# A change to a kernel

A Trainium2 kernel in raw Bass. Each change is traced through the code before it is run; then its result is given, and at the end why.

## The inputs

From the reference program:

~~~python
kernel_name = 'mk_adaln_ffn_d1_seqx_r4_e41378'
_drawn_inputs = setup_inputs
def setup_inputs(seed: int=0):
    np.random.seed(seed)
    _w = jnp.asarray
    def _rec_inputs():
        import jax
        import jax.numpy as jnp
        _rk = jax.random.key(seed)
        x = -7.109e-05 + 0.9999 * jax.random.normal(jax.random.fold_in(_rk, 1), (128, 64, 1024), jnp.float32)
        _lenS = 64 - jax.random.randint(jax.random.fold_in(_rk, 7), (128,), 0, max(1, 64 // 4) + 1, jnp.int32)
        _lenS2 = 64 - jax.random.randint(jax.random.fold_in(_rk, 8), (128,), 0, max(1, 64 // 4) + 1, jnp.int32)
        itok_B_0_15 = jax.random.randint(jax.random.fold_in(_rk, 11), (128,), 0, 16, jnp.int32)
        return (x, itok_B_0_15)
    x, itok_B_0_15 = _rec_inputs()
    def _L0_cond_setup():
        import jax, jax.numpy as jnp
        import numpy as np
        NUM_CONDITIONS = 16
        IN_CH = 64
        OUT_CH = 64
        B = 64
        T = 1024
        key = jax.random.key(seed)
        k_x, k_w, k_c = jax.random.split(key, 3)
        x = jax.random.normal(k_x, (B, IN_CH, T), dtype=jnp.float32)
        bound = float(np.sqrt(6.0 / IN_CH))
        weights = jax.random.uniform(k_w, (NUM_CONDITIONS, IN_CH, OUT_CH), dtype=jnp.float32, minval=-bound, maxval=bound)
        condition = jax.random.randint(k_c, (B,), 0, NUM_CONDITIONS, dtype=jnp.int64)
        return {'x': x, 'weights': weights, 'condition': condition}
    _L0_cond_all = _L0_cond_setup()
    _L0_cond_in = {k: v for k, v in _L0_cond_all.items() if k in ('weights',)}
    del _L0_cond_all
    def _L0_ffn_setup():
        import jax, jax.numpy as jnp
        import numpy as np
        FP8_MAX = 448.0
        EPS = 1e-12
        key = jax.random.key(seed)
        k1, k2 = jax.random.split(key)
        x = jax.random.normal(k1, (4, 512, 1024), dtype=jnp.float32)
        weight = jax.random.normal(k2, (1024, 1024), dtype=jnp.float32) * 0.02
        bias = jnp.zeros((1024,), dtype=jnp.float32)
        return {'x': x, 'weight': weight, 'bias': bias}
    _L0_ffn_all = _L0_ffn_setup()
    _L0_ffn_in = {k: v for k, v in _L0_ffn_all.items() if k in ('weight', 'bias')}
    del _L0_ffn_all
    return {'x': x, 'itok_B_0_15': itok_B_0_15, 'L0_cond_weights': _L0_cond_in['weights'], 'L0_ffn_weight': _L0_ffn_in['weight'], 'L0_ffn_bias': _L0_ffn_in['bias']}
def setup_inputs(seed=0):
    import zlib
    import numpy as np
    out = dict(_drawn_inputs(seed))
    spreads = {'L0_ffn_bias': (0.0, 0.1)}
    factors = {}
    for name, (base, spread) in spreads.items():
        noise = np.random.default_rng([zlib.crc32(name.encode()), seed]).standard_normal(out[name].shape)
        drawn = base * np.exp(spread * noise) if base else spread * noise
        out[name] = jnp.asarray(drawn.astype(out[name].dtype))
    for name, factor in factors.items():
        out[name] = (out[name] * factor).astype(out[name].dtype)
    return out
~~~

## The kernel

This version passes the check below.

~~~python
import concourse.bass as bass
from concourse import mybir
from contextlib import ExitStack
F32 = mybir.dt.float32
F16 = mybir.dt.float16
I16 = mybir.dt.int16
I32 = mybir.dt.int32
ALU = mybir.AluOpType
ACT = mybir.ActivationFunctionType
AX_X = mybir.AxisListType.X
P = 128
BANK = 512
Q_MAX = 448.0
EPS = 1e-12
RING = 8
SELS = 4
SLOTS = 49
TRANSIT = 5
HOLD = 6
def adaln_ffn_kernel(nc: bass.Bass, x, x_half, cond, cond_w, ffn_wt, ffn_b, out):
    B, C, T = x.shape
    D = C
    NCOND = cond_w.shape[1] // D
    _, O = ffn_wt.shape
    PAIRS = B * C // P
    TC = T // P
    HALVES = O // BANK
    TURNS = PAIRS // RING
    GROUPS = PAIRS // SELS
    assert 2 * C == P and NCOND * D == T and T == 2 * BANK and O == HALVES * BANK and TC == 8 and PAIRS == 64
    x_rows = x.rearrange("b c t -> (b c) t")
    out_rows = out.rearrange("b c t -> (b c) t")
    LAST = PAIRS - RING
    PLACED = LAST - 1
    IN_PSUM = (PAIRS - 3, PAIRS - 2, PAIRS - 1)
    spilled = [13 + 8 * k // 3 for k in range(14)]
    flipped = list(range(4, 48, 8))
    kept = [p for p in range(PLACED) if p not in spilled and p not in flipped]
    N_SPILL = len(spilled)
    assert len(kept) + len(flipped) == SLOTS - RING and not set(spilled) & set(flipped)
    W_AT = SLOTS - TC
    W_SCALE_AT = 34
    W_GROUP = 9
    def w_max_at(c):
        return 14 + 2 * c
    def w_clip_at(c):
        return 38 + 2 * c
    def w_free_at(c):
        return 38 + 4 * (c // 2)
    def place_first():
        free = [(0, slot, None) for slot in range(RING, W_AT)]
        free += [(w_free_at(c), W_AT + c, PAIRS + c) for c in range(TC)]
        slot_of, before = {}, {}
        for p in range(PLACED):
            taken = min((f for f in free if f[0] <= p), key=lambda f: f[:2])
            free.remove(taken)
            slot_of[p], before[p] = taken[1:]
            if p in spilled:
                free.append((p + HOLD, taken[1], p))
        return slot_of, before
    slot_of, before = place_first()
    def x_slot(p):
        return SLOTS if p == PAIRS - 1 else p % RING
    def y_slot(p):
        return slot_of[p] if p < PLACED else p % RING
    N_X = 2
    AHEAD = 2
    CYCLE = 16
    CYCLE_AT = AHEAD + 1 + CYCLE
    order = [PAIRS - 3, PAIRS - 2, PLACED, PAIRS - 1] + list(range(PLACED + 1, PAIRS - len(IN_PSUM))) + kept + spilled
    for k, p in enumerate(flipped):
        order.insert(20 + 7 * k, p)
    flip_steps = [order.index(p) for p in flipped]
    emptied = [n for n in range(CYCLE_AT - 1, PAIRS) if order[n] in kept]
    back_at = [emptied[j * len(emptied) // N_SPILL] for j in range(N_SPILL)]
    FLIP_ROUND = 11
    FLIP_TURN = 8
    def rounds(n):
        return sum(k not in flip_steps for k in range(n + 1))
    in_x_q = [n for n in range(PAIRS) if n not in flip_steps and n != AHEAD]
    def y_before(n):
        return n if n == AHEAD else n - 1
    def result_before(n):
        return n - 3 if AHEAD < n <= AHEAD + 2 else n - CYCLE if n >= CYCLE_AT else None
    def x_slot2(n):
        if n < N_X:
            return x_slot(order[n])
        return y_slot2(y_before(n)) if result_before(n) is None else x_slot2(result_before(n))
    def y_slot2(n):
        return y_slot2(back_at[spilled.index(order[n])]) if order[n] in spilled else y_slot(order[n])
    def x_count(p):
        return p // RING + (p % RING > 0)
    LAST_PARTS = [slice(0, BANK), slice(BANK, BANK + BANK // 2), slice(BANK + BANK // 2, O)]
    FIRST_PIECES = [(0, 1), (1, 3), (3, TC)]
    with ExitStack() as ctx:
        def sb(name, shape, dt):
            return ctx.enter_context(nc.sbuf_tensor(name, shape, dt))
        def sem(name):
            return ctx.enter_context(nc.semaphore(name))
        slots = sb("slots", [P, SLOTS + 1, T], F32)
        w_qt = sb("w_qt", [P, TC, O], F16)
        w_sel = sb("w_sel", [P, SELS, P], F32)
        x_q = sb("x_q", [P, 2, T], I16)
        cond_in = sb("cond_in", [1, B], I32)
        w_max = sb("w_max", [P, TC], F32)
        y_max = sb("y_max", [P, PAIRS + 1], F32)
        part_max = sb("part_max", [P, 2], F32)
        all_max = sb("all_max", [P, 2], F32)
        scale = sb("scale", [P, 2], F32)
        scal = sb("scal", [P, 3], F32)
        y_dram = nc.dram_tensor("y_dram", [N_SPILL * P, T], F32)
        bias = slots[:, SLOTS, :]
        w_all = slots[:, SLOTS, :].rearrange("p (k d) -> p k d", k=NCOND)
        consts = x_q[:, :, :].rearrange("p b t -> p (b t)").bitcast(F32)
        ident = consts[:, 0:P]
        ones = consts[:, P:2 * P]
        cond_raw = consts[0:1, 2 * P:2 * P + B].bitcast(I32)
        x_q_ahead = w_sel[:, :, :].rearrange("p q d -> p (q d)").bitcast(I16)
        w_pair = consts[:, 3 * P:4 * P]
        def x_q_of(n):
            return x_q_ahead if n == AHEAD else x_q[:, in_x_q.index(n) % 2, :]
        def turned(k):
            return slots[:, y_slot2(flip_steps[k]), 0:BANK].bitcast(F16)
        def w_raw(c):
            return slots[:, W_AT + c, :]
        def w_int(c):
            return w_qt[:, c, :].bitcast(I16)
        ps_y = ctx.enter_context(nc.psum_tensor("ps_y", [P, 2, T], F32))
        ps_o = ctx.enter_context(nc.psum_tensor("ps_o", [P, 2, O], F32))
        last_quarter = ps_y[:, 0, 0:BANK // 2]
        max_rows = ps_o[:, 0, 0:P]
        unread = ps_o[:, 0, BANK:]
        def y_at(p):
            return ps_o[:, 1, :] if p == IN_PSUM[0] else ps_y[:, p % 2, :]
        s_cond = sem("cond_ready")
        s_wcond = sem("cond_w_loaded")
        s_wload = [sem(f"w_loaded{c}") for c in range(TC)]
        s_xload = [sem(f"x_loaded{r}") for r in range(RING)]
        s_spill = [sem(f"y_spilled{r}") for r in range(TRANSIT)]
        s_xback = [sem(f"x_loaded_again{r}") for r in range(RING)]
        s_yback = [sem(f"y_back{r}") for r in range(4)]
        s_stored = [sem(f"out_stored{r}") for r in range(RING)]
        s_zero = sem("consts_zeroed")
        s_ones = sem("ones_ready")
        s_const = sem("consts_ready")
        s_sel = sem("w_sel_ready")
        s_bias = sem("bias_loaded")
        s_chain = sem("dve_chain")
        s_part = sem("max_of_each_partition")
        s_rows = sem("max_in_all_rows")
        s_scal = sem("scales_ready")
        s_wint = sem("w_rounded")
        s_wclip = sem("w_clipped")
        s_round = sem("y_rounded")
        s_biased = sem("x_plus_bias_ready")
        s_xq = sem("x_q_ready")
        s_xhalf = {p: [sem(f"x{p}_loaded{h}") for h in range(2)] for p in (0, PAIRS - 1)}
        s_yfirst = sem("last_y_first_half_done")
        s_rfirst = sem("first_pieces_rounded")
        s_xqfirst = sem("first_pieces_of_x_q_ready")
        s_flround = sem("flipped_y_rounded")
        s_flclip = sem("flipped_y_clipped")
        s_turned = [sem(f"flipped_y_turned{k}") for k in range(len(flipped))]
        s_warm = sem("array_kept_busy")
        s_y = sem("y_done")
        s_yred = sem("y_reduced")
        s_ycopy = sem("y_copied")
        s_main = sem("product_done")
        s_fin = sem("out_ready")
        block = ctx.enter_context(nc.Block())
        @block.sync
        def _(sp):
            def load_x(p):
                if p in s_xhalf:
                    for h in range(2):
                        half_t = slice(h * BANK, (h + 1) * BANK)
                        sp.dma_start(slots[:, x_slot(p), half_t], x_rows[p * P:(p + 1) * P, half_t]
                                     ).then_inc(s_xhalf[p][h], 16)
                    return
                rows = x_half[flipped.index(p)] if p in flipped else x_rows[p * P:(p + 1) * P, :]
                sp.dma_start(slots[:, p % RING, :], rows).then_inc(s_xload[p % RING], 16)
            def spill(p):
                sp.wait_ge(s_ycopy, 2 + p + 1)
                j = spilled.index(p)
                sp.dma_start(y_dram[j * P:(j + 1) * P, :], slots[:, y_slot(p), :]).then_inc(s_spill[j % TRANSIT], 16)
            sp.dma_start(slots[:, SLOTS, :], cond_w).then_inc(s_wcond, 16)
            for p in range(RING):
                load_x(p)
            for p in range(LAST):
                sp.wait_ge(s_y, RING + p + 1)
                if p < PLACED:
                    load_x(p + RING)
                if p - 1 in spilled:
                    spill(p - 1)
                if p % 3 == 0 and p // 3 < TC:
                    c = p // 3
                    sp.dma_start(w_raw(c), ffn_wt[c * P:(c + 1) * P, :]).then_inc(s_wload[c], 16)
            def load_again(n):
                m = result_before(n)
                if m is None:
                    sp.wait_ge(s_round, rounds(y_before(n)))
                else:
                    sp.wait_ge(s_stored[m % RING], 16 * (m // RING + 1))
                sp.dma_start(slots[:, x_slot2(n), :], x_rows[order[n] * P:(order[n] + 1) * P, :]
                             ).then_inc(s_xback[n % RING], 16)
            def store(n):
                sp.wait_ge(s_fin, 2 + n + 1)
                sp.dma_start(out_rows[order[n] * P:(order[n] + 1) * P, :], slots[:, x_slot2(n), :]
                             ).then_inc(s_stored[n % RING], 16)
            def y_back(j):
                sp.wait_ge(s_round, rounds(back_at[j]))
                sp.dma_start(slots[:, y_slot2(back_at[j]), :], y_dram[j * P:(j + 1) * P, :]).then_inc(s_yback[j % 4], 16)
            sp.wait_ge(s_sel, PAIRS)
            load_x(PAIRS - 1)
            sp.wait_ge(s_y, RING + PAIRS)
            sp.dma_start(bias, ffn_b.rearrange("(a o) -> a o", a=1).broadcast_to([P, O])).then_inc(s_bias, 16)
            load_again(AHEAD)
            loaded = AHEAD + 1
            for n in range(PAIRS - 1):
                if n < AHEAD:
                    store(n)
                ahead = n + 3 if n + 3 < CYCLE_AT else n + 6
                while loaded <= min(ahead, PAIRS - 1):
                    load_again(loaded)
                    loaded += 1
                if n >= AHEAD:
                    store(n)
                if n in back_at:
                    y_back(back_at.index(n))
            for k, part in enumerate(LAST_PARTS):
                sp.wait_ge(s_fin, 2 + PAIRS + k)
                sp.dma_start(out_rows[order[PAIRS - 1] * P:(order[PAIRS - 1] + 1) * P, part],
                             slots[:, x_slot2(PAIRS - 1), part]).then_inc(s_stored[RING - 1], 16)
            for r in range(RING):
                sp.wait_ge(s_stored[r], 16 * (TURNS + (r == RING - 1) * (len(LAST_PARTS) - 1)))
        @block.gpsimd
        def _(pool):
            pool.memset(w_sel[:, :, :], 0.0).then_inc(s_zero, 1)
            pool.memset(ident, 0.0).then_inc(s_zero, 1)
            pool.wait_ge(s_zero, 2)
            pool.affine_select(out=ident, in_=ident, compare_op=ALU.not_equal, fill=1.0, base=0,
                               pattern=[[-1, P]], channel_multiplier=1).then_inc(s_const, 1)
            def select(group, first=False, flip=False, chunks=()):
                for q in range(SELS):
                    if q % 2 == 0:
                        _, idx = nc.values_load_multi_w_load_instructions(
                            cond_in[0:1, bass.ds((group * SELS + q) * 2, 4)], engines=[mybir.EngineType.Pool],
                            min_val=0, max_val=NCOND - 1,
                            skip_runtime_bounds_check_because="cond_in is clamped to the table's range")
                    if first and q == 0:
                        pool.wait_ge(s_wcond, 16)
                    pool.wait_ge(s_y, group * SELS + (RING - SELS + q + 1))
                    for h in range(2):
                        for g in range(2):
                            if g == h or (flip and q == 0):
                                rows, cols = slice(g * C, (g + 1) * C), slice(h * D, (h + 1) * D)
                                block_w = w_all[rows, bass.ds(idx[2 * (q % 2) + h], 1), :].rearrange("p a d -> p (a d)")
                                last = pool.tensor_copy(w_pair[rows, cols] if flip and q == 0 else w_sel[rows, q, cols],
                                                        block_w)
                    last.then_inc(s_sel, 1)
                    if chunks and q % 2 == 1:
                        pool.wait_ge(s_sel, group * SELS + q + 1)
                        round_w(chunks[q // 2])
                        pool.wait_ge(s_wint, 1 + chunks[q // 2] + 1)
            def round_w(c):
                pool.wait_ge(s_wint, 1 + c)
                pool.tensor_scalar(w_int(c), w_raw(c), scal[:, 0:1], 0.0, ALU.mult, ALU.add).then_inc(s_wint, 1)
            pool.wait_ge(s_const, 1)
            pool.wait_ge(s_cond, 17)
            select(0, first=True)
            with pool.Fori(0, (W_GROUP - 1) // 2) as two:
                select(two * 2 + 1, flip=True)
                select(two * 2 + 2)
            pool.sem_inc(s_wint, 1)
            pool.wait_ge(s_scal, 1)
            for k in range(TC // 2):
                group = W_GROUP + k
                select(group, flip=group * SELS in flipped, chunks=(2 * k, 2 * k + 1))
            with pool.Fori(W_GROUP + TC // 2, GROUPS) as group:
                select(group)
        @block.tensor
        def _(pe):
            pe.sem_inc(s_y, RING)
            pe.sem_inc(s_main, 2)
            def spread_max(col):
                pe.wait_ge(s_part, col + 1)
                pe.matmul(max_rows, part_max[:, col:col + 1].broadcast_to([P, P]), ident, start=True, stop=True
                          ).then_inc(s_rows, 1)
            def keep_busy(count):
                for _ in range(count):
                    last = pe.matmul(unread, w_qt[:, 0, 0:P], w_qt[:, 0, BANK:], start=True, stop=True)
                return last
            def y_of(p):
                pe.wait_ge(s_sel, p + 1)
                if p not in IN_PSUM:
                    pe.wait_ge(s_ycopy, p + 1)
                elif p > IN_PSUM[0]:
                    pe.wait_ge(s_ycopy, 2 + IN_PSUM[0])
                if p not in s_xhalf:
                    pe.wait_ge(s_xload[p % RING], 16 * x_count(p))
                if p in flipped:
                    for g in range(2):
                        for h in range(2):
                            rows, cols = slice(g * C, (g + 1) * C), slice(h * D, (h + 1) * D)
                            last = pe.matmul(y_at(p)[cols, g * BANK:(g + 1) * BANK], w_pair[rows, cols],
                                             slots[rows, p % RING, h * BANK:(h + 1) * BANK], start=True, stop=True,
                                             tile_position=(g * C, h * D))
                    last.then_inc(s_y, 1)
                    return
                for c in range(TC):
                    if p in s_xhalf and c % (TC // 2) == 0:
                        pe.wait_ge(s_xhalf[p][c // (TC // 2)], 16)
                    last = pe.matmul(y_at(p)[:, c * P:(c + 1) * P], slots[:, x_slot(p), c * P:(c + 1) * P],
                                     w_sel[:, p % SELS, :], start=True, stop=True)
                    if p == PAIRS - 1 and c == TC // 2 - 1:
                        last.then_inc(s_yfirst, 1)
                last.then_inc(s_y, 1)
            pe.wait_ge(s_ones, 1)
            for _ in range(10):
                pe.matmul(unread[:, 0:P], ones, ones, start=True, stop=True)
            pe.wait_ge(s_const, 1)
            for p in range(PAIRS - 1):
                if p == W_SCALE_AT:
                    spread_max(0)
                y_of(p)
            pe.wait_ge(s_wclip, TC)
            y_of(PAIRS - 1)
            keep_busy(5)
            spread_max(1)
            keep_busy(6).then_inc(s_warm, 1)
            def product_half(buf, n, c, weights):
                half_out = slice(n * BANK, (n + 1) * BANK)
                return pe.matmul(ps_o[:, buf, half_out], weights[:, c * P:(c + 1) * P].bitcast(F16),
                                 w_qt[:, c, half_out], start=(c == 0), stop=(c == TC - 1))
            def product_waits(n):
                pe.wait_ge(s_fin, n + 1)
                if n in flip_steps:
                    pe.wait_ge(s_turned[flip_steps.index(n)], 16)
                else:
                    pe.wait_ge(s_xq, rounds(n))
            def product(n):
                product_waits(n)
                weights = turned(flip_steps.index(n)) if n in flip_steps else x_q_of(n)
                for c in range(TC):
                    for half in range(HALVES):
                        last = product_half(n % 2, half, c, weights)
                last.then_inc(s_main, 1)
            pe.wait_ge(s_warm, 1)
            for c in range(TC):
                for k, (first, end) in enumerate(FIRST_PIECES):
                    if c == first and end < TC:
                        pe.wait_ge(s_xqfirst, k + 1)
                    if c == first and end == TC:
                        pe.wait_ge(s_xq, 1)
                for n in range(HALVES):
                    last = product_half(0, n, c, x_q_of(0))
            last.then_inc(s_main, 1)
            for n in range(1, PAIRS - 1):
                product(n)
            product_waits(PAIRS - 1)
            for c in range(TC):
                last = product_half(1, 0, c, x_q_of(PAIRS - 1))
            last.then_inc(s_main, 1)
            for part, bank in zip(LAST_PARTS[1:], (ps_o[:, 1, LAST_PARTS[1]], last_quarter)):
                for c in range(TC):
                    last = pe.matmul(bank, x_q_of(PAIRS - 1)[:, c * P:(c + 1) * P].bitcast(F16),
                                     w_qt[:, c, part], start=(c == 0), stop=(c == TC - 1))
                last.then_inc(s_main, 1)
        @block.scalar
        def _(act):
            act.dma_start(cond_raw, cond.rearrange("(a b) -> a b", a=1)).then_inc(s_cond, 16)
            act.sem_inc(s_ycopy, 2)
            for p in range(IN_PSUM[0]):
                slot = y_slot(p)
                gone = before.get(p)
                if gone in spilled:
                    j = spilled.index(gone)
                    act.wait_ge(s_spill[j % TRANSIT], 16 * (j // TRANSIT + 1))
                    act.wait_ge(s_yred, 2 + gone + 1)
                elif gone is not None:
                    act.wait_ge(s_wint, 1 + gone - PAIRS + 1)
                act.wait_ge(s_y, RING + p + 1)
                act.activation(slots[:, slot, :], ps_y[:, p % 2, :], ACT.Copy).then_inc(s_ycopy, 1)
            def round_y(n, y):
                if n in in_x_q[2:]:
                    act.wait_ge(s_main, 2 + in_x_q[in_x_q.index(n) - 2] + 1)
                act.activation(x_q_of(n), y, ACT.Copy, scale=scal[:, 1:2]).then_inc(s_round, 1)
            act.wait_ge(s_scal, 2)
            for n in range(PAIRS):
                if n == 0:
                    for first, end in FIRST_PIECES:
                        piece = slice(first * P, end * P)
                        act.activation(x_q[:, 0, piece], y_at(order[0])[:, piece], ACT.Copy, scale=scal[:, 1:2]
                                       ).then_inc(s_round if end == TC else s_rfirst, 1)
                elif order[n] in IN_PSUM:
                    round_y(n, y_at(order[n]))
                elif n not in flip_steps:
                    if order[n] in spilled:
                        j = spilled.index(order[n])
                        act.wait_ge(s_yback[j % 4], 16 * (j // 4 + 1))
                    round_y(n, slots[:, y_slot2(n), :])
                if n + FLIP_ROUND in flip_steps:
                    k = flip_steps.index(n + FLIP_ROUND)
                    if k == 0:
                        act.wait_ge(s_main, 2 + AHEAD + 1)
                    else:
                        act.wait_ge(s_turned[k - 1], 16)
                    act.activation(x_q_ahead, slots[:, y_slot2(flip_steps[k]), :], ACT.Copy, scale=scal[:, 1:2]
                                   ).then_inc(s_flround, 1)
                if n + FLIP_TURN in flip_steps:
                    k = flip_steps.index(n + FLIP_TURN)
                    act.wait_ge(s_flclip, k + 1)
                    act.dma_start_transpose(turned(k).rearrange("p (c q) -> p c q", c=TC), x_q_ahead.bitcast(F16)
                                            ).then_inc(s_turned[k], 16)
        @block.vector
        def _(dve):
            done = [0]
            def link(ins):
                done[0] += 1
                ins.then_inc(s_chain, 1)
                dve.wait_ge(s_chain, done[0])
            def scales(col):
                dve.wait_ge(s_rows, col + 1)
                link(dve.tensor_reduce(all_max[:, col:col + 1], max_rows, axis=AX_X, op=ALU.max))
                link(dve.tensor_scalar(scale[:, col:col + 1], all_max[:, col:col + 1], 1.0 / Q_MAX, EPS,
                                       ALU.mult, ALU.max))
                dve.reciprocal(scal[:, col:col + 1], scale[:, col:col + 1]).then_inc(s_scal, 1)
            dve.memset(ones, 1.0).then_inc(s_ones, 1)
            dve.sem_inc(s_yred, 2)
            dve.sem_inc(s_fin, 2)
            dve.wait_ge(s_cond, 16)
            dve.tensor_scalar(cond_in[:, :], cond_raw, 0.0, float(NCOND - 1), ALU.max, ALU.min).then_inc(s_cond, 1)
            def reduce_y(p, y):
                dve.tensor_reduce(y_max[:, p:p + 1], y, axis=AX_X, op=ALU.max, apply_absolute_value=True
                                  ).then_inc(s_yred, 1)
            for p in range(IN_PSUM[0]):
                dve.wait_ge(s_ycopy, 2 + p + 1)
                reduce_y(p, slots[:, y_slot(p), :])
                for c in range(TC):
                    if w_max_at(c) == p:
                        dve.wait_ge(s_wload[c], 16)
                        link(dve.tensor_reduce(w_max[:, c:c + 1], w_raw(c), axis=AX_X, op=ALU.max,
                                               apply_absolute_value=True))
                if p == w_max_at(TC):
                    dve.tensor_reduce(part_max[:, 0:1], w_max[:, :], axis=AX_X, op=ALU.max).then_inc(s_part, 1)
                if p == W_SCALE_AT - 1:
                    scales(0)
                for c in range(TC):
                    if w_clip_at(c) == p:
                        dve.wait_ge(s_wint, 1 + c + 1)
                        dve.tensor_scalar(w_qt[:, c, :], w_int(c), -Q_MAX, Q_MAX, ALU.max, ALU.min
                                          ).then_inc(s_wclip, 1)
            for p in IN_PSUM[:-1]:
                dve.wait_ge(s_y, RING + p + 1)
                reduce_y(p, y_at(p))
            p = IN_PSUM[-1]
            for h in range(2):
                if h == 0:
                    dve.wait_ge(s_yfirst, 1)
                else:
                    dve.wait_ge(s_y, RING + p + 1)
                dve.tensor_reduce(y_max[:, p + h:p + h + 1], y_at(p)[:, h * BANK:(h + 1) * BANK], axis=AX_X,
                                  op=ALU.max, apply_absolute_value=True).then_inc(s_yred, 1)
            dve.wait_ge(s_yred, 2 + PAIRS + 1)
            dve.tensor_reduce(part_max[:, 1:2], y_max[:, :], axis=AX_X, op=ALU.max).then_inc(s_part, 1)
            scales(1)
            dve.tensor_tensor(scal[:, 2:3], scale[:, 0:1], scale[:, 1:2], ALU.mult).then_inc(s_scal, 1)
            dve.wait_ge(s_scal, 3)
            def clip(n):
                dve.wait_ge(s_round, rounds(n))
                dve.tensor_scalar(x_q_of(n).bitcast(F16), x_q_of(n), -Q_MAX, Q_MAX, ALU.max, ALU.min
                                  ).then_inc(s_xq, 1)
            def add_bias(n):
                if n >= N_X:
                    dve.wait_ge(s_xback[n % RING], 16 * (n // RING + (n % RING >= N_X)))
                xn = slots[:, x_slot2(n), :]
                dve.tensor_tensor(xn, xn, bias, ALU.add).then_inc(s_biased, 1)
            def finish(n, part=slice(0, O), more=0, product=None):
                dve.wait_ge(s_main, n + 3 + more)
                dve.wait_ge(s_biased, n + 1)
                xn = slots[:, x_slot2(n), part]
                product = ps_o[:, n % 2, part] if product is None else product
                dve.scalar_tensor_tensor(xn, product, scal[:, 2:3], xn, ALU.mult, ALU.add).then_inc(s_fin, 1)
            for k, (first, end) in enumerate(FIRST_PIECES):
                piece = slice(first * P, end * P)
                if end == TC:
                    dve.wait_ge(s_round, 1)
                else:
                    dve.wait_ge(s_rfirst, k + 1)
                dve.tensor_scalar(x_q[:, 0, piece].bitcast(F16), x_q[:, 0, piece], -Q_MAX, Q_MAX, ALU.max, ALU.min
                                  ).then_inc(s_xq if end == TC else s_xqfirst, 1)
            clip(1)
            dve.wait_ge(s_bias, 16)
            add_bias(0)
            for n in range(PAIRS - 2):
                finish(n)
                if n + 2 not in flip_steps:
                    clip(n + 2)
                add_bias(n + 1)
                if n + FLIP_ROUND in flip_steps:
                    dve.wait_ge(s_flround, flip_steps.index(n + FLIP_ROUND) + 1)
                    dve.tensor_scalar(x_q_ahead.bitcast(F16), x_q_ahead, -Q_MAX, Q_MAX, ALU.max, ALU.min
                                      ).then_inc(s_flclip, 1)
            add_bias(PAIRS - 1)
            finish(PAIRS - 2)
            for k, part in enumerate(LAST_PARTS):
                finish(PAIRS - 1, part, k, last_quarter if k == 2 else None)
def kernel(x, itok_B_0_15, L0_cond_weights, L0_ffn_weight, L0_ffn_bias):
    import numpy as np
    import concourse.bacc as bacc
    from concourse.bass_utils import run_bass_kernel_spmd
    by_c = np.asarray(L0_cond_weights).transpose(1, 0, 2).reshape(L0_cond_weights.shape[1], -1)
    pairs = np.asarray(x).reshape(-1, 2, x.shape[1], 2, x.shape[2] // 2)[4:48:8]
    x_half = pairs.transpose(0, 3, 2, 1, 4).reshape(len(pairs), 2 * x.shape[1], x.shape[2])
    inputs = {"x": x, "x_half": x_half, "cond": itok_B_0_15, "cond_w": np.concatenate([by_c, by_c]),
              "ffn_wt": np.asarray(L0_ffn_weight).T, "ffn_b": L0_ffn_bias}
    nc = bacc.Bacc("TRN2", target_bir_lowering=False, num_devices=1, dynamic_dma_scratch_size=512)
    arrays, args = {}, []
    for name, a in inputs.items():
        a = np.ascontiguousarray(a)
        arrays[f"in_{name}"] = a
        args.append(nc.dram_tensor(f"in_{name}", a.shape, mybir.dt.from_np(a.dtype), kind="ExternalInput").ap())
    out = nc.dram_tensor("out", arrays["in_x"].shape, F32, kind="ExternalOutput").ap()
    adaln_ffn_kernel(nc, *args, out)
    result = run_bass_kernel_spmd(nc, [arrays], core_ids=[0])
    return result.results[0]["out"]
~~~

## The check

Each version is built for the chip and then run in the instruction-level simulator with its race detector on. The run must end, and the outputs must be finite and agree with the reference within bounds. A version can fail by a data race, a semaphore race, a deadlock, NaN or inf, wrong values, a read of memory that it has not written, or a refusal by the build. The simulator fills memory that was never written with NaN and refuses most reads of bytes that still belong to an earlier tile.

## Change 1, to the kernel above

~~~diff
--- before.py
+++ after.py
@@ -32,14 +32,21 @@
     out_rows = out.rearrange("b c t -> (b c) t")
     LAST = PAIRS - RING
     PLACED = LAST - 1
-    IN_PSUM = (PAIRS - 3, PAIRS - 2, PAIRS - 1)
-    spilled = [13 + 8 * k // 3 for k in range(14)]
-    flipped = list(range(4, 48, 8))
-    kept = [p for p in range(PLACED) if p not in spilled and p not in flipped]
+    IN_PSUM = (LAST, LAST + 1, PAIRS - 1)
+    spilled = [5, 12, 19, 26, 28, 29, 30, 33, 35, 38, 41, 42, 45, 47]
+    flipped = [PLACED] + list(range(LAST + 2, PAIRS - 1))
+    copied = [p for p in range(PAIRS) if p not in IN_PSUM]
+    kept = [p for p in copied if p not in spilled and p not in flipped]
     N_SPILL = len(spilled)
-    assert len(kept) + len(flipped) == SLOTS - RING and not set(spilled) & set(flipped)
+    assert len(kept) + len(flipped) == SLOTS - 2 and not set(spilled) & set(flipped)
+    def copies(p):
+        return sum(k <= p for k in copied)
+    LAST_SEL = 52
+    FLIP_W = 5
+    selected = list(range(PLACED + 1)) + [PAIRS - 1] + list(range(PLACED + 1, PAIRS - 1))
     W_AT = SLOTS - TC
-    W_SCALE_AT = 34
+    W_AT_PAIR = (2, 5, 8, 9, 15, 17, 20, 22)
+    W_SCALE_AT = 33
     W_GROUP = 9
     def w_max_at(c):
         return 14 + 2 * c
@@ -67,7 +74,7 @@
     AHEAD = 2
     CYCLE = 16
     CYCLE_AT = AHEAD + 1 + CYCLE
-    order = [PAIRS - 3, PAIRS - 2, PLACED, PAIRS - 1] + list(range(PLACED + 1, PAIRS - len(IN_PSUM))) + kept + spilled
+    order = [IN_PSUM[0], IN_PSUM[1], kept[0], IN_PSUM[2]] + kept[1:] + spilled
     for k, p in enumerate(flipped):
         order.insert(20 + 7 * k, p)
     flip_steps = [order.index(p) for p in flipped]
@@ -116,7 +123,7 @@
         ones = consts[:, P:2 * P]
         cond_raw = consts[0:1, 2 * P:2 * P + B].bitcast(I32)
         x_q_ahead = w_sel[:, :, :].rearrange("p q d -> p (q d)").bitcast(I16)
-        w_pair = consts[:, 3 * P:4 * P]
+        w_pair = consts[:, 3 * P:(3 + FLIP_W) * P].rearrange("p (k d) -> p k d", k=FLIP_W)
         def x_q_of(n):
             return x_q_ahead if n == AHEAD else x_q[:, in_x_q.index(n) % 2, :]
         def turned(k):
@@ -125,13 +132,14 @@
             return slots[:, W_AT + c, :]
         def w_int(c):
             return w_qt[:, c, :].bitcast(I16)
-        ps_y = ctx.enter_context(nc.psum_tensor("ps_y", [P, 2, T], F32))
-        ps_o = ctx.enter_context(nc.psum_tensor("ps_o", [P, 2, O], F32))
-        last_quarter = ps_y[:, 0, 0:BANK // 2]
-        max_rows = ps_o[:, 0, 0:P]
-        unread = ps_o[:, 0, BANK:]
+        ps = ctx.enter_context(nc.psum_tensor("ps", [P, 4, T], F32))
+        last_quarter = ps[:, 3, 0:BANK // 2]
+        max_rows = [ps[:, buf, 0:P] for buf in (2, 0)]
+        unread = [ps[:, buf, BANK:] for buf in (2, 0)]
         def y_at(p):
-            return ps_o[:, 1, :] if p == IN_PSUM[0] else ps_y[:, p % 2, :]
+            return ps[:, 2 + IN_PSUM.index(p) if p in IN_PSUM[:2] else p % 2, :]
+        def product_at(n):
+            return ps[:, 2 * (n % 2), :]
         s_cond = sem("cond_ready")
         s_wcond = sem("cond_w_loaded")
         s_wload = [sem(f"w_loaded{c}") for c in range(TC)]
@@ -180,7 +188,7 @@
                 rows = x_half[flipped.index(p)] if p in flipped else x_rows[p * P:(p + 1) * P, :]
                 sp.dma_start(slots[:, p % RING, :], rows).then_inc(s_xload[p % RING], 16)
             def spill(p):
-                sp.wait_ge(s_ycopy, 2 + p + 1)
+                sp.wait_ge(s_ycopy, 2 + copies(p))
                 j = spilled.index(p)
                 sp.dma_start(y_dram[j * P:(j + 1) * P, :], slots[:, y_slot(p), :]).then_inc(s_spill[j % TRANSIT], 16)
             sp.dma_start(slots[:, SLOTS, :], cond_w).then_inc(s_wcond, 16)
@@ -192,8 +200,8 @@
                     load_x(p + RING)
                 if p - 1 in spilled:
                     spill(p - 1)
-                if p % 3 == 0 and p // 3 < TC:
-                    c = p // 3
+                if p in W_AT_PAIR:
+                    c = W_AT_PAIR.index(p)
                     sp.dma_start(w_raw(c), ffn_wt[c * P:(c + 1) * P, :]).then_inc(s_wload[c], 16)
             def load_again(n):
                 m = result_before(n)
@@ -240,26 +248,35 @@
             pool.wait_ge(s_zero, 2)
             pool.affine_select(out=ident, in_=ident, compare_op=ALU.not_equal, fill=1.0, base=0,
                                pattern=[[-1, P]], channel_multiplier=1).then_inc(s_const, 1)
-            def select(group, first=False, flip=False, chunks=()):
+            def place_w(p, h):
+                cols = slice(h * D, (h + 1) * D)
+                if p in flipped:
+                    return slice(0, P), w_pair[:, flipped.index(p) % FLIP_W, cols]
+                rows = slice(h * C, (h + 1) * C)
+                return rows, w_sel[rows, p % SELS, cols]
+            def indices(pairs):
+                _, idx = nc.values_load_multi_w_load_instructions(
+                    cond_in[0:1, bass.ds(pairs * 4, 4)], engines=[mybir.EngineType.Pool], min_val=0, max_val=NCOND - 1,
+                    skip_runtime_bounds_check_because="cond_in is clamped to the table's range")
+                return idx
+            def take(p, idx):
+                for h in range(2):
+                    rows, place = place_w(p, h)
+                    last = pool.tensor_copy(place, w_all[rows, bass.ds(idx[2 * (p % 2) + h], 1), :]
+                                            .rearrange("p a d -> p (a d)"))
+                last.then_inc(s_sel, 1)
+            def select(group, first=False, chunks=()):
                 for q in range(SELS):
                     if q % 2 == 0:
-                        _, idx = nc.values_load_multi_w_load_instructions(
-                            cond_in[0:1, bass.ds((group * SELS + q) * 2, 4)], engines=[mybir.EngineType.Pool],
-                            min_val=0, max_val=NCOND - 1,
-                            skip_runtime_bounds_check_because="cond_in is clamped to the table's range")
+                        idx = indices(group * (SELS // 2) + q // 2)
                     if first and q == 0:
                         pool.wait_ge(s_wcond, 16)
                     pool.wait_ge(s_y, group * SELS + (RING - SELS + q + 1))
-                    for h in range(2):
-                        for g in range(2):
-                            if g == h or (flip and q == 0):
-                                rows, cols = slice(g * C, (g + 1) * C), slice(h * D, (h + 1) * D)
-                                block_w = w_all[rows, bass.ds(idx[2 * (q % 2) + h], 1), :].rearrange("p a d -> p (a d)")
-                                last = pool.tensor_copy(w_pair[rows, cols] if flip and q == 0 else w_sel[rows, q, cols],
-                                                        block_w)
-                    last.then_inc(s_sel, 1)
+                    take(q, idx)
                     if chunks and q % 2 == 1:
                         pool.wait_ge(s_sel, group * SELS + q + 1)
+                        if chunks[0] == 0 and q == 1:
+                            pool.wait_ge(s_scal, 1)
                         round_w(chunks[q // 2])
                         pool.wait_ge(s_wint, 1 + chunks[q // 2] + 1)
             def round_w(c):
@@ -268,41 +285,49 @@
             pool.wait_ge(s_const, 1)
             pool.wait_ge(s_cond, 17)
             select(0, first=True)
-            with pool.Fori(0, (W_GROUP - 1) // 2) as two:
-                select(two * 2 + 1, flip=True)
-                select(two * 2 + 2)
+            with pool.Fori(1, W_GROUP) as group:
+                select(group)
             pool.sem_inc(s_wint, 1)
-            pool.wait_ge(s_scal, 1)
             for k in range(TC // 2):
-                group = W_GROUP + k
-                select(group, flip=group * SELS in flipped, chunks=(2 * k, 2 * k + 1))
-            with pool.Fori(W_GROUP + TC // 2, GROUPS) as group:
-                select(group)
+                select(W_GROUP + k, chunks=(2 * k, 2 * k + 1))
+            for p in selected[LAST_SEL:]:
+                idx = indices(p // 2)
+                done = selected.index(p)
+                if (p in flipped) != (selected[done - 1] in flipped):
+                    pool.wait_ge(s_sel, done)
+                if p in flipped:
+                    k = flipped.index(p)
+                    if k >= FLIP_W:
+                        pool.wait_ge(s_y, RING + flipped[k - FLIP_W] + 1)
+                else:
+                    user = max(n for n in range(p) if n % SELS == p % SELS and n not in flipped)
+                    pool.wait_ge(s_y, RING + user + 1)
+                take(p, idx)
         @block.tensor
         def _(pe):
             pe.sem_inc(s_y, RING)
             pe.sem_inc(s_main, 2)
             def spread_max(col):
                 pe.wait_ge(s_part, col + 1)
-                pe.matmul(max_rows, part_max[:, col:col + 1].broadcast_to([P, P]), ident, start=True, stop=True
+                pe.matmul(max_rows[col], part_max[:, col:col + 1].broadcast_to([P, P]), ident, start=True, stop=True
                           ).then_inc(s_rows, 1)
             def keep_busy(count):
                 for _ in range(count):
-                    last = pe.matmul(unread, w_qt[:, 0, 0:P], w_qt[:, 0, BANK:], start=True, stop=True)
+                    last = pe.matmul(unread[1], w_qt[:, 0, 0:P], w_qt[:, 0, BANK:], start=True, stop=True)
                 return last
             def y_of(p):
-                pe.wait_ge(s_sel, p + 1)
-                if p not in IN_PSUM:
-                    pe.wait_ge(s_ycopy, p + 1)
-                elif p > IN_PSUM[0]:
-                    pe.wait_ge(s_ycopy, 2 + IN_PSUM[0])
+                pe.wait_ge(s_sel, selected.index(p) + 1)
+                if p in copied or p == PAIRS - 1:
+                    pe.wait_ge(s_ycopy, copies(p - 1) + 1)
+                elif p == IN_PSUM[0]:
+                    pe.wait_ge(s_scal, 1)
                 if p not in s_xhalf:
                     pe.wait_ge(s_xload[p % RING], 16 * x_count(p))
                 if p in flipped:
                     for g in range(2):
                         for h in range(2):
                             rows, cols = slice(g * C, (g + 1) * C), slice(h * D, (h + 1) * D)
-                            last = pe.matmul(y_at(p)[cols, g * BANK:(g + 1) * BANK], w_pair[rows, cols],
+                            last = pe.matmul(y_at(p)[cols, g * BANK:(g + 1) * BANK], w_pair[rows, flipped.index(p) % FLIP_W, cols],
                                              slots[rows, p % RING, h * BANK:(h + 1) * BANK], start=True, stop=True,
                                              tile_position=(g * C, h * D))
                     last.then_inc(s_y, 1)
@@ -317,7 +342,7 @@
                 last.then_inc(s_y, 1)
             pe.wait_ge(s_ones, 1)
             for _ in range(10):
-                pe.matmul(unread[:, 0:P], ones, ones, start=True, stop=True)
+                pe.matmul(unread[0][:, 0:P], ones, ones, start=True, stop=True)
             pe.wait_ge(s_const, 1)
             for p in range(PAIRS - 1):
                 if p == W_SCALE_AT:
@@ -325,12 +350,14 @@
                 y_of(p)
             pe.wait_ge(s_wclip, TC)
             y_of(PAIRS - 1)
+            pe.wait_ge(s_ycopy, 2 + len(copied))
+            pe.wait_ge(s_yred, 2 + PAIRS - 1)
             keep_busy(5)
             spread_max(1)
             keep_busy(6).then_inc(s_warm, 1)
             def product_half(buf, n, c, weights):
                 half_out = slice(n * BANK, (n + 1) * BANK)
-                return pe.matmul(ps_o[:, buf, half_out], weights[:, c * P:(c + 1) * P].bitcast(F16),
+                return pe.matmul(product_at(buf)[:, half_out], weights[:, c * P:(c + 1) * P].bitcast(F16),
                                  w_qt[:, c, half_out], start=(c == 0), stop=(c == TC - 1))
             def product_waits(n):
                 pe.wait_ge(s_fin, n + 1)
@@ -361,7 +388,7 @@
             for c in range(TC):
                 last = product_half(1, 0, c, x_q_of(PAIRS - 1))
             last.then_inc(s_main, 1)
-            for part, bank in zip(LAST_PARTS[1:], (ps_o[:, 1, LAST_PARTS[1]], last_quarter)):
+            for part, bank in zip(LAST_PARTS[1:], (product_at(1)[:, LAST_PARTS[1]], last_quarter)):
                 for c in range(TC):
                     last = pe.matmul(bank, x_q_of(PAIRS - 1)[:, c * P:(c + 1) * P].bitcast(F16),
                                      w_qt[:, c, part], start=(c == 0), stop=(c == TC - 1))
@@ -370,7 +397,7 @@
         def _(act):
             act.dma_start(cond_raw, cond.rearrange("(a b) -> a b", a=1)).then_inc(s_cond, 16)
             act.sem_inc(s_ycopy, 2)
-            for p in range(IN_PSUM[0]):
+            for p in copied:
                 slot = y_slot(p)
                 gone = before.get(p)
                 if gone in spilled:
@@ -379,8 +406,11 @@
                     act.wait_ge(s_yred, 2 + gone + 1)
                 elif gone is not None:
                     act.wait_ge(s_wint, 1 + gone - PAIRS + 1)
-                act.wait_ge(s_y, RING + p + 1)
-                act.activation(slots[:, slot, :], ps_y[:, p % 2, :], ACT.Copy).then_inc(s_ycopy, 1)
+                if p == copied[-1]:
+                    act.wait_ge(s_yred, 2 + p + 1)
+                else:
+                    act.wait_ge(s_y, RING + p + 1)
+                act.activation(slots[:, slot, :], y_at(p), ACT.Copy).then_inc(s_ycopy, 1)
             def round_y(n, y):
                 if n in in_x_q[2:]:
                     act.wait_ge(s_main, 2 + in_x_q[in_x_q.index(n) - 2] + 1)
@@ -421,7 +451,7 @@
                 dve.wait_ge(s_chain, done[0])
             def scales(col):
                 dve.wait_ge(s_rows, col + 1)
-                link(dve.tensor_reduce(all_max[:, col:col + 1], max_rows, axis=AX_X, op=ALU.max))
+                link(dve.tensor_reduce(all_max[:, col:col + 1], max_rows[col], axis=AX_X, op=ALU.max))
                 link(dve.tensor_scalar(scale[:, col:col + 1], all_max[:, col:col + 1], 1.0 / Q_MAX, EPS,
                                        ALU.mult, ALU.max))
                 dve.reciprocal(scal[:, col:col + 1], scale[:, col:col + 1]).then_inc(s_scal, 1)
@@ -433,9 +463,13 @@
             def reduce_y(p, y):
                 dve.tensor_reduce(y_max[:, p:p + 1], y, axis=AX_X, op=ALU.max, apply_absolute_value=True
                                   ).then_inc(s_yred, 1)
-            for p in range(IN_PSUM[0]):
-                dve.wait_ge(s_ycopy, 2 + p + 1)
-                reduce_y(p, slots[:, y_slot(p), :])
+            for p in range(PAIRS - 1):
+                if p in copied[:-1]:
+                    dve.wait_ge(s_ycopy, 2 + copies(p))
+                    reduce_y(p, slots[:, y_slot(p), :])
+                else:
+                    dve.wait_ge(s_y, RING + p + 1)
+                    reduce_y(p, y_at(p))
                 for c in range(TC):
                     if w_max_at(c) == p:
                         dve.wait_ge(s_wload[c], 16)
@@ -450,9 +484,6 @@
                         dve.wait_ge(s_wint, 1 + c + 1)
                         dve.tensor_scalar(w_qt[:, c, :], w_int(c), -Q_MAX, Q_MAX, ALU.max, ALU.min
                                           ).then_inc(s_wclip, 1)
-            for p in IN_PSUM[:-1]:
-                dve.wait_ge(s_y, RING + p + 1)
-                reduce_y(p, y_at(p))
             p = IN_PSUM[-1]
             for h in range(2):
                 if h == 0:
@@ -479,7 +510,7 @@
                 dve.wait_ge(s_main, n + 3 + more)
                 dve.wait_ge(s_biased, n + 1)
                 xn = slots[:, x_slot2(n), part]
-                product = ps_o[:, n % 2, part] if product is None else product
+                product = product_at(n)[:, part] if product is None else product
                 dve.scalar_tensor_tensor(xn, product, scal[:, 2:3], xn, ALU.mult, ALU.add).then_inc(s_fin, 1)
             for k, (first, end) in enumerate(FIRST_PIECES):
                 piece = slice(first * P, end * P)
@@ -510,7 +541,7 @@
     import concourse.bacc as bacc
     from concourse.bass_utils import run_bass_kernel_spmd
     by_c = np.asarray(L0_cond_weights).transpose(1, 0, 2).reshape(L0_cond_weights.shape[1], -1)
-    pairs = np.asarray(x).reshape(-1, 2, x.shape[1], 2, x.shape[2] // 2)[4:48:8]
+    pairs = np.asarray(x).reshape(-1, 2, x.shape[1], 2, x.shape[2] // 2)[[55, 58, 59, 60, 61, 62]]
     x_half = pairs.transpose(0, 3, 2, 1, 4).reshape(len(pairs), 2 * x.shape[1], x.shape[2])
     inputs = {"x": x, "x_half": x_half, "cond": itok_B_0_15, "cond_w": np.concatenate([by_c, by_c]),
               "ffn_wt": np.asarray(L0_ffn_weight).T, "ffn_b": L0_ffn_bias}
~~~

### Trace

1. The hunks, in order.
- Constants: IN_PSUM becomes (56, 57, 63); `spilled` is a new list of 14; flipped = [55, 58..62]; adds `copied`, `copies`, LAST_SEL, FLIP_W, `selected`, W_AT_PAIR; W_SCALE_AT is 33.
- `order` is rebuilt.
- `w_pair` grows to five blocks of consts (inside x_q).
- PSUM is one tensor of four 2-bank buffers; max_rows, unread, y_at and product_at are remapped.
- sync: spill count and weight load times.
- Pool: select, take and the tail loop; the s_scal wait moves.
- PE: waits in y_of, two new waits before keep_busy, and bank remaps.
- ACT: loops over `copied`, with an s_yred wait for the last copy.
- DVE: one loop over 0..62; products remapped.
- Host: x_half indices.

2. Sizes. PAIRS=64, LAST=56, PLACED=55. `copied` is 0..55 and 58..62, 61 pairs. kept = 61-14-6 = 41, all in 0..54. 41+6 = 47 = SLOTS-2, so the assert holds. y_slot: p<55 uses slot_of, while 55, 58..62 use p%8 = 7, 2, 3, 4, 5, 6. Slots 0 and 1 belong to x of pairs 56 and 57, which is N_X=2. PSUM is 4*4096 = 16 KiB, exactly full.

3. place_first. Free slots are 8..40 (33), plus W slots 41+c at times 38,38,42,42,46,46,50,50, plus spilled slots at p+6: 11,18,25,32,34,35,36,39,41,44,47,48,51,53. Supply is 33+8+14 = 55 for 55 pairs.
Pairs 0..32 take 8..40. From p=33, entries with time ≤ p go lowest time first: 33←11, 34←18, 35←25, 36←32, 37←34, 38←35, 39←36, 40←38(W0), 41←38(W1), 42←39, 43←41, 44←42(W2), 45←42(W3), 46←44, 47←46(W4), 48←46(W5), 49←47, 50←48, 51←50(W6), 52←50(W7), 53←51, 54←53. Every entry is available in time.

4. Does a reused spill slot wait for its own spill? Pair 33 replaces spilled pair 5: the wait is s_spill[0]≥16 and s_yred≥2+6. Spill j+5 shares semaphore j%5. For j=0 the threshold 16 could be mixed only if j=5 were issued before j=0 finished; ACT waits for j=0 before copy 33, but spill 5 (pair 29) is issued at sync's p=30. The threshold for j=0 is 16, and the j=5 DMA (pair 29) may start before anything has waited on j=0. Sync issues spill(29) after y 30 exists, while the ACT wait for j=0 happens at copy 33. Can both be in flight on s_spill[0]?
In the old code j=0 was pair 13 with reuse at p=33 or so, while j=5 was pair 26. That also preceded any wait for j=0: old entries at 19, and pairs 33.. take them. So this shape existed with TRANSIT=5. Yet the page's rule is that the counts mix when in flight together. In the new list, j=0 spills at 5 and j=5 at 29, 24 pairs apart. j=1 (12) and j=6 (30), j=2 (19) and j=7 (33), j=3 (26) and j=8 (35), j=4 (28) and j=9 (38), j=5 (29) and j=10 (41).
Are increments ordered with waits? Copy 33 waits for j=0, 34 for j=1, 35 for j=2, 36 for j=3, 37 for j=4, 38 for j=5, 39 for j=6, 42 for j=7, 43 for j=8, 46 for j=9.
Spill j=8 (pair 35) is issued after ycopy of 35, while j=3 is waited on only at copy 36. Threshold 16 on s_spill[3] could be met from both if j=3 were unfinished. Old: spilled = 13,15,18,21,23,26,29,31,34,37,39,42,45,47, freed at 19,21,24,27,29,32,35,37,40,43,...; 33←13, 34←15, 35←18, 36←21, 37←23, 38←26; the old j=8 was pair 34, whose j=3 wait was at 36. The same overlap therefore stood in the version that passed, and there the spacing was 13 pairs against 9 now.

5. Can that tightened gap be judged by a race detector? j=4 (pair 28) against j=9 (pair 38): the wait for j=4 is at copy 37, before ycopy 38, so it is ordered. j=3 against j=8: spill(35) waits for ycopy ≥ 2+36, which does not include copy 36's wait. In the old version spill(26), j=5, was likewise issued with no wait on the semaphore of spill(13), j=0, and that version passed. The physical gap of nine pairs is many microseconds against a transfer of a few, so the mix does not occur in time.

6. W slot timing. W_AT_PAIR loads c at pairs 2..22; w_max_at(c) = 14+2c, through 28. c=7 is loaded at 22 and used at 28. w_max_at(8)=30 gives part_max; PE's spread_max(0) comes before y_of(33); DVE scales(0) at p=32. DVE at 32 needs s_rows, and PE needs only y_of(32) done and part_max from DVE at 30. This closes. Slots 41..48 have no earlier user.

7. Rounded weights. Pool group 9 covers pairs 36..39. At q=1 it waits for s_scal≥1, then rounds chunks 0 and 1 after q=1 and q=3; group 10 gives 2,3; group 11 gives 4,5; group 12 (48..51) gives 6,7. s_wint for chunk 0 waits ≥1, set by sem_inc. DVE clips at 38+2c, chunk 7 at pair 52. Clip 0 at DVE pair 38 needs Pool's chunk 0, rounded after select(37), which needs s_y≥36+5+1 = 42, that is pair 33 done. No cycle. ACT copy 40 (W0) waits for s_wint≥2, and copy 52 (W7) for s_wint≥9, which comes after select(51), needing s_y ≥ 8+48. Closes.
Is w_int(c) ordered against PE reads of w_qt? keep_busy comes after s_wclip≥8. Closes.
Does a select read cond indices correctly? indices(pairs) with pairs = group*2+q//2 gives offset 4*pairs, as (group*4+q)*2 did. take(q, idx) in a loop passes q as p, so `p in flipped` is false for 0..3. Closes.

8. Pool tail. selected = 0..55, 63, 58? The list is range(56)+[63]+range(56,63), so position 56 is pair 63 and 57.. are 56..62. LAST_SEL=52; groups 0..12 cover 0..51. The tail is 52,53,54,55,63,56,57,58..62. For 52: previous 51, neither flipped; user = 48, s_y≥57. For 53, 54: users 49, 50. For 55 (flipped, k=0): wait s_sel≥55, no PE wait, writes w_pair[:,0]. For 63: done=56, waits s_sel≥56; user = max n<63 with n%4==3, not flipped: 59 is flipped, 55 is flipped, so 51; s_y≥60. For 56: user 52. For 57: user 53. 58: k=1, waits s_sel≥58. 59, 60, 61 take k=2,3,4; 62: k=5 → slot 0, waits s_y≥8+55+1. Closes.
w_sel for 63 sits in row 3; nothing else in 56..62 uses row 3, since 59 is flipped. w_sel row 2 for 54 is read by PE and not overwritten.

9. w_pair aliases. consts is x_q as [128,1024] F32: w_pair spans columns 384..1023, the rest of it. cond_raw occupies columns 256..319 and ident 0..127. w_pair [:, k, cols] copies to 128 partitions from w_all rows 0..127, with the table duplicated by concatenation. Matmul reads w_pair[rows, k, cols]: rows g, cols h. Each block h placed in both row groups. For flipped p, output partitions cols(h) get x rows g with weights of batch h; the same arithmetic as before. x_q's first write at `x_q[:,0,...]` (columns 0..511 F32) is after s_scal≥2, so after all y. Closes.

10. sync x load of pair 63 into slot 49 (w_all) waits for s_sel≥64, all selects. y of 63 on PE comes last and waits for s_wclip. load_x(p+8) for p<55 loads up to 62 into p%8; slot p%8 was read by y p, s_y ≥ 8+p+1. Closes. flipped.index picks x_half rows in order 55,58..62, matching the host list.

11. PE PSUM waits. p ≤55: buffer p%2 and s_ycopy≥copies(p-1)+1 = p+1, meaning copies up to p-2 are done (2+p-1). Does the buffer also have a DVE reader? Not for copied[:-1]. p=56: buffer 2, s_scal≥1, max_rows[0] read by DVE before scal. p=57: buffer 3, no wait; unused before. p=58: buffer 0; copies(57)=56, wait 57 → copy 54 done (2+55). Buffer 0's last user was 54. p=59: buffer 1; copies(58)+1 = 58 → 56 copies done, through 55. p=60: 59 → copy 58. p=62: 61 → copy 60 done. p=63: buffer 1; copies(62)+1 = 62 → 60 copies, through 61. Buffer 1 last held 61. Closes; DVE reads 56 and 57 from PSUM, and 62 through y_at(62)=buffer 0, ACT waiting for s_yred≥2+63 before copying it, so no bank conflict.

12. s_yred order: DVE reduces 0..62 in order, count 2+p+1 after p. ACT copy 62 waits 65 = DVE reduce 62 done. DVE waits s_y≥71 for 62; no cycle. Then h=0 and h=1 add two: 2+65 = 67 = 2+PAIRS+1. Closes. The new wait `s_yred ≥ 2+PAIRS-1 = 65` plus ycopy≥63 covers buffer 0 before keep_busy.
y_at(63) is buffer 1 (p%2), read by the DVE halves; keep_busy writes buffer 0. max_rows[1] is buffer 0 bank 0 and unread[1] is bank 1; scales(1) reads bank 0 while keep_busy(6) writes bank 1. Separate banks.

13. Products. product_at(0)=buffer 0, product_at(1)=buffer 2. Product 0 writes buffer 0 bank 0 after max_rows read: s_xqfirst depends on scal≥2. Product 1 overwrites buffer 2, holding y 56 = order[0]; ACT must have rounded it: s_xq≥rounds(1)=2 covers round 0. order[1]=57 in buffer 3, read by ACT only. order[3]=63 in buffer 1, never overwritten by products. last_quarter is buffer 3 bank 6, y 57 long rounded. Old products used both ps_o buffers alike.
s_yfirst half: DVE reads bank of buffer 1 half 0 while PE writes half 1. Closes.

14. order. [56, 57, kept[0]=0, 63] + kept[1:] + spilled, with flips inserted at 20,27,34,41,48,55. Length 3+1+40+14+6 = 64. AHEAD=2: order[2]=pair 0, y from slot 8, x_q_ahead (w_sel). ACT writes w_sel after scal≥2, so all PE y are done. flip y read at `slots[:, y_slot2(flip_step)]`: slots 7,2..6. x_slot2(2) = y_slot2(2) = slot 8, loaded after s_round≥rounds(2). x_slot2(3)=y_slot2(2)? y_before(3)=2, but result_before(3)=0 since 2<3≤4, so x_slot2(0)=slot 0. x_slot2(4)=x_slot2(1)=slot 1. x_slot2(5)=y_slot2(4), a kept pair; order[3]=63 is y_before(4), which is not used because result_before(4)=1. n=5..18 use y of n-1, all kept (order[4..17]). From 19 results of n-16. Thus order[18] onward keep their slots until y_back.
Bias reuses slot 49 after s_y≥72, while x_slot(63)=49; x[63] was its y input only. In x_slot2, order[3] uses slot 0. Closes.

15. back_at. emptied = n in 18..63 with order[n] kept. order[4..] holds 40 kept plus 6 flips up to position 49 and beyond: kept[1:] occupies positions 4..43 without flips; with flips at 20,27,34,41 and 48 (before non-flip position 44), kept end at position 47. emptied = 18..47 minus {20,27,34,41} = 26. back_at[j] = emptied[j*26//14]: indices 0,1,3,5,7,9,11,13,14,16,18,20,22,24 → emptied: 18,19,21,22,23,24,25,26,28,29,30,31,32,33,35,36,37,38,39,40,42,43,44,45,46,47 → 18,19,22,24,26,29,31,33,35,37,39,42,44,46. Spilled start at position 49 (48 is a flip), with 55 a flip, to 63.
y_back for j=13 is issued at sync n=46 for order 63. ACT waits s_yback[j%4] at 16*(j//4+1). j=0 (n=18) and j=4 (n=26) share a semaphore with the first ACT wait at n=49; the old shape had the same unwaited sequence, and consecutive issues lie eight steps apart.
Is the spilled DRAM write complete before y_back reads it? For j=0..13 the free entries waited by ACT are all 14: 33..54 consumed the one at 53 (pair 47) at pair 54. Every spill is thus waited on by ACT before round 0, and sync's s_round wait carries that order. Closes.

16. Flip transposes. FLIP_ROUND 11: n=9 for k=0 waits s_main≥5, product 2 done with w_sel. turned(k) writes into the slot of y itself after s_flclip. Is that slot still in use as x? Slots 2..7: nothing else. DVE flclip at n+11, ordering n=9. At flip_step 55 the round comes at n=44 and turn at 47. The last copy, pair 62, has slot 6. Its x was slot 6: ACT copy 62 overwrites x of 62, read by PE for y 62. The wait there is s_yred≥65, DVE after s_y≥71. Transitive. For 55: copy to slot 7, which held x 55; load_x(63) goes to slot 49, so no later load. 58 → slot 2, x 58 consumed by s_y≥67. Closes.
The old code had placed 55..60 similarly.

17. ACT order: copies of 58..62 happen in order while DVE reduces 56, 57 between. DVE at p=55 waits s_ycopy≥2+56. PE for 58 needs copies through 54. PE for 56 needs s_scal≥1, early. No cycle. PE y 63 waits s_wclip≥8, DVE at pair 52. Closes.

18. Reading back the riskiest points: the grown w_pair over x_q, closed by s_scal≥2; w_sel row 3 for pair 63 selected early, closed by s_y≥60; PSUM buffer 0 after pair 62, closed by s_ycopy≥63 with s_yred≥65; and spill j=3 against j=8 on one semaphore, for which this trace names no ordering line, as before. No access is found without an ordering line, except that inherited doubt. The forecast is a pass, the residual doubt being a semaphore race on s_spill.

Verdict before the run: it passes the check (chance of passing: 80 in 100).

### Result

The version passed the check.

## Why change 1 passed

A near version failed with a data race:

~~~text
PsumBankConflict: PSUM bank conflict (core 0): Activation READ(ps) and the earlier DVE READ(ps) both use PSUM bank 0, partitions 0-31, and nothing orders them: the earlier instruction is DVE instruction #85 and engine Activation is only synchronized with DVE instructions through #67.
Prior Instruction I-3854 : DVE TensorReduce wait:S[y_done]>=71 out=[dt.float32@y_max_set+62:[[65, 128], [1, 1]]] in=[dt.float32@ps_set:[[4096, 128], [1, 1024]]] op=AluOpType.max axis=AxisListType.X apply_absolute_value=True  update:S[y_reduced]++1
[cut]
~~~

From that version to this one:

~~~diff
--- before.py
+++ after.py
@@ -407,5 +407,8 @@
                 elif gone is not None:
                     act.wait_ge(s_wint, 1 + gone - PAIRS + 1)
-                act.wait_ge(s_y, RING + p + 1)
+                if p == copied[-1]:
+                    act.wait_ge(s_yred, 2 + p + 1)
+                else:
+                    act.wait_ge(s_y, RING + p + 1)
                 act.activation(slots[:, slot, :], y_at(p), ACT.Copy).then_inc(s_ycopy, 1)
             def round_y(n, y):
~~~

The easiest place to break is pair 62, the last of `copied`. It lands in `y_at(62)`, buffer 0 of `ps`, and both engines read it there. DVE runs `reduce_y(62, y_at(62))` after `s_y` reaches 8+63 = 71, and ACT copies it to slot 6. For every earlier copied pair, DVE reduces the SBUF copy after `s_ycopy`, so the two engines do not meet in PSUM.

The near version let ACT go on value `RING + p + 1` of `s_y`, the same 71. Its message names the pair: the DVE TensorReduce waiting for `y_done>=71` and writing `y_max` column 62, against an Activation READ of bank 0. ACT was synchronized only through DVE instruction #67, and the reduce is #85. The passing version replaces this with `act.wait_ge(s_yred, 2 + p + 1)`, 65, which that reduce's own increment supplies.

The deciding rule is in the message and in the Trainium skill's PSUM page: two engines on one bank and quadrant collide even when both only read. Pairs 56, 57 and 63 are also reduced from PSUM, but ACT rounds them only after `s_scal` reaches 2. PE's `s_ycopy` ≥ 63 and `s_yred` ≥ 65 then protect buffer 0 from `keep_busy`. Chip behaviour was not run.

The trace in hindsight. The forecast was right. Step 12 decided it, with `s_yred` ≥ 65 before ACT's copy of pair 62.

Step 8 is false in "58: k=1, waits s_sel≥58": `selected.index(58)` is 59, so the wait is for 59. Step 13 is false in "order[1]=57 in buffer 3, read by ACT only": DVE also reduces pair 57 from PSUM, as step 11 says. Step 9 is false in "cond_raw occupies columns 256..319": B is 128, so it occupies 256..383, which still ends where `w_pair` begins. Step 15's "consecutive issues lie eight steps apart" holds for j=0 and j=4 but not in general; on one `s_yback` semaphore the gaps are 8 to 10.

Step 5 rested on a guess about transfer time. The pass shows that the checker accepts the shared `s_spill` and `s_yback` counts here. It does not settle them on a chip. The earlier passing kernel shares them too.

To carry over. When a change makes a second engine read a PSUM result directly, check that one engine's read waits for the other's completion and not only for the matmul, because two reads of one bank and quadrant also conflict.
